# A change to a kernel

A Trainium2 kernel in raw Bass. Each change is traced through the code before it is run; then its result is given, and at the end why.

## The inputs

From the reference program:

~~~python
kernel_name = 'mk_adj_ffn_d2_adj_r2_249f7d'
~~~

The reference program's inputs, by name, type and shape:

~~~text
x: float32 [2048, 128]
adj: float32 [2048, 2048]
L0_gnn_gat_W: float32 [3, 128, 128]
L0_gnn_gat_a: float32 [3, 256, 1]
L0_gnn_edge_Wih: float32 [384, 128]
L0_gnn_edge_Whh: float32 [384, 128]
L0_gnn_edge_bih: float32 [384]
L0_gnn_edge_bhh: float32 [384]
L0_gnn_node_Wih: float32 [384, 128]
L0_gnn_node_Whh: float32 [384, 128]
L0_gnn_node_bih: float32 [384]
L0_gnn_node_bhh: float32 [384]
L0_ffn_W_fx: float32 [512, 128]
L0_ffn_b_fx: float32 [512]
L0_ffn_W_x: float32 [512, 128]
L0_ffn_b_x: float32 [512]
L0_ffn_W_slice: float32 [64, 64]
L0_ffn_b_slice: float32 [64]
L0_ffn_temperature: float32 [1, 8, 1, 1]
L0_ffn_hy_in_w: float32 [1168, 512]
L0_ffn_hy_conv_w: float32 [640, 3]
L0_ffn_hy_conv_b: float32 [640]
L0_ffn_hy_dt_bias: float32 [8]
L0_ffn_hy_A_log: float32 [8]
L0_ffn_hy_D: float32 [8]
L0_ffn_hy_fcD_w: float32 [8, 512]
L0_ffn_hy_norm_w: float32 [512]
L0_ffn_hy_out_w: float32 [512, 512]
L0_ffn_out_w: float32 [128, 512]
L0_ffn_out_b: float32 [128]
L1_gnn_H_v: float32 [128, 1]
L1_ffn_gamma: float32 [128]
L1_ffn_beta: float32 [128]
L1_ffn_Wr: float32 [128, 8]
L1_ffn_br: float32 [8]
L1_ffn_W1: float32 [8, 128, 256]
L1_ffn_b1: float32 [8, 256]
L1_ffn_W2: float32 [8, 256, 128]
L1_ffn_b2: float32 [8, 128]
~~~

## The kernel

This version passes the check below. Parts that the changes do not touch are left out, as marked.

~~~python
from contextlib import ExitStack
import numpy as np
import concourse.bass as bass
from concourse import mybir
ALU = mybir.AluOpType
ACT = mybir.ActivationFunctionType
AX = mybir.AxisListType
F32 = mybir.dt.float32
BF16 = mybir.dt.bfloat16
U8 = mybir.dt.uint8
P = 128
N = 2048
D = 128
NT = N // P
CH = 512
NC = N // CH
TC = CH // P
HEADS = 3
NS = 2 * HEADS
K = NT * HEADS
RING = 6
EPS = 1e-5
FLOOR = 1e30
NEG = 9e15
FAR = 3e38
GAT_ALPHA = 0.2
SLOPES = 8
G = 64
DI = 512
CB = DI // P
EXPERTS = 8
HID = 256
HC = HID // P
LOGIT_BANKS = (4, 5, 3)
def numbered(*names):
    return {name: n + 1 for n, name in enumerate(names)}
HY_PE = numbered("slice_w", "slice_b", "snorm", "tokens", "bcdt", "x", "decay", "z", "gram", "skip8", "x_rows", "skip",
                 "y", "power", "out", "value")
HY_DVE = numbered("bias_cols", "inv_temp", "slice_w", "slice_b", "snorm_eps", "snorm_inv", "tok_w", "snorm_n",
                  "tok_b0", "tok_b1", "tok0", "tok1", "dt_in", "dt_neg", "dt_nabs", "dt", "decay_rate", "decay_in",
                  "pad", "conv0", "conv1", "conv01", "conv2", "conv012", "conv_b", "weight_dt", "xbc", "x_twice",
                  "gram", "skip8", "weight", "z", "skip", "y", "yg", "sq", "rms", "yn", "ynw", "ot0", "ot1")
HY_ACT = numbered("rate", "dt_exp", "dt_ln", "decay_exp", "conv_sig", "z_sig", "x_rows", "rms_std", "value")
def reached(eng, sem, value):
    if isinstance(value, int) and value <= 0:
        return
    eng.wait_ge(sem, value)
def graph_block(nc: bass.Bass, a: dict, out: bass.AP):
    ctx = ExitStack()
    with ctx:
        def sb(name, shape, dt=F32):
            return ctx.enter_context(nc.sbuf_tensor(name, shape, dt))
        def sem(name):
            return ctx.enter_context(nc.semaphore(name))
        ps = ctx.enter_context(nc.psum_tensor("ps", [P, 8, CH], F32))
        ident = sb("ident", [P, P])
        noteye = sb("noteye", [P, P])
        eps_col = sb("eps_col", [P, 1])
        table_in = sb("table_in", [P, 1])
        xr = sb("xr", [P, NT, D])
        hrow = sb("hrow", [P, NT, D])
        hT = sb("hT", [P, N])
        nsT = sb("nsT", [P, N])
        hW = sb("hW", [P, NT, HEADS * D])
        eb = sb("eb", [P, NS, N])
        arow = sb("arow", [P, 2, N])
        nb = sb("nb", [P, N])
        mneg = sb("mneg", [P, N], U8)
        ring = sb("ring", [P, RING, N])
        pat = sb("pat", [P, 2, N])
        esT = hrow[:, :, :].rearrange("p t d -> p (t d)")
        def cutter(area, size):
            at = [0]
            def piece(n):
                at[0] += n
                assert at[0] <= size, at
                return area[:, at[0] - n:at[0]]
            return piece
        st6 = sb("st6", [P, NT * 6])[:, :].rearrange("p (t s) -> p t s", t=NT)
        mv = sb("mv", [P, NT * 2])[:, :].rearrange("p (t s) -> p t s", t=NT)
        std = sb("std", [P, NT])[:, :]
        rstd = sb("rstd", [P, NT])[:, :]
        gatWT = sb("gatWT", [P, HEADS * D])[:, :]
        gatA = sb("gatA", [P, NS])[:, :].rearrange("p (s h) -> p s h", s=2)
        wa = sb("wa", [P, NS])[:, :]
        WT = [sb(f"WT{k}", [P, 3 * D])[:, :] for k in range(4)]
        gb = sb("gb", [P, 12])[:, :].rearrange("p (k g) -> p k g", k=4)
        gbs = sb("gbs", [P, 6])[:, :].rearrange("p (k g) -> p k g", k=2)
        diag = sb("diag", [P, NT])[:, :]
# ... lines 90 to 96 left out
        NEG_SLOT = [s for s in range(3) if s != (NT - 1) % 3]
# ... lines 98 to 114 left out
        ZX = 2 * DI + 2 * G + 2 * SLOPES
# ... lines 116 to 148 left out
        PADW = G + 2
# ... lines 150 to 165 left out
        cute = cutter(nsT[:, D:N], N - D)
        wexp = [(cute(HID), cute(HC * D).rearrange("p (c d) -> p c d", c=HC)) for _ in range(2)]
        wr, hv, gamma, beta = cute(EXPERTS), cute(1), cute(1), cute(1)
        b1 = cute(EXPERTS * HC).rearrange("p (e c) -> p e c", e=EXPERTS)
        b2, br, prio = cute(D), cute(EXPERTS), cute(EXPERTS)
        hid = pat[:, :, 0:2 * CH].rearrange("p u (c n) -> p u c n", c=HC)
        cutr = cutter(nb, N)
        route, top, hot1, hot2, wfull = (cutr(NT * EXPERTS).rearrange("p (t e) -> p t e", t=NT) for _ in range(5))
        v1, v2, ky, ew, w1 = (cutr(NT) for _ in range(5))
        wT = eb[0:EXPERTS, 1, :]
        OUT_COUNT = 16 * NC
        ld_x = [sem(f"ld_x{q}") for q in range(NC)]
# ... lines 178 to 180 left out
        out_stored = sem("out_stored")
        ln_bn, ln_stats, ln_std, ln_rstd, ln_row, ln_tp, ln_hT = (
            sem("ln_" + s) for s in ("bn", "stats", "std", "rstd", "row", "tp", "hT"))
        aggregated = [0]
        wa_mm, wa_sb, u_mm, parts_ok = sem("wa_mm"), sem("wa_sb"), sem("u_mm"), sem("parts_ok")
# ... lines 186 to 212 left out
        row2_in = [sem(f"row2_in{u}") for u in range(2)]
        g_prod, g_mask, g_min, g_score, g_exp, g_tp, g_out, g_mm, g_den, x3_ok = (
            sem("g_" + x) for x in ("prod", "mask", "min", "score", "exp", "tp", "out", "mm", "den", "x3_ok"))
        r_mm, r_dlt, r_exp, r_w, r_tp, r_wT, b2_mm, b2_ok = (
            sem(x) for x in ("r_mm", "r_dlt", "r_exp", "r_w", "r_tp", "r_wT", "b2_mm", "b2_ok"))
        up_mm, gelu_ok, down_mm, acc_ok = sem("up_mm"), sem("gelu_ok"), sem("down_mm"), sem("acc_ok")
        HY_LOADS = ((in_wT, "in_wT"), (wfxT, "wfxT"), (bfx, "bfx"), (cw, "cw"), (cb, "cb"), (dtb, "dtb"), (alog, "alog"),
                    (m_rs, "m_rs"), (m_rt, "m_rt"), (m_st, "m_st"), (outb, "outb"), (fcDT, "fcDT"), (headsel, "headsel"),
                    (d_head, "d_head"),
                    (nwcol, "nwcol"), (outT, "outT"), (outwT, "outwT"))
        MOE_LOADS = ((wr, "Wr"), (hv, "hv"), (gamma, "gamma"), (beta, "beta"), (b1, "b1"), (b2[0:EXPERTS, :], "b2"),
                     (br, "br"), (prio, "prio"))
        loop_waits = sem("loop_waits")
        def waited(eng):
            eng.sem_inc(loop_waits, 1)
        block = ctx.enter_context(nc.Block())
        @block.sync
        def _(sp):
# ... lines 231 to 255 left out
            def rows(t, u, i):
                reached(sp, p_ready, 3 * (t - 1))
                sp.dma_start(arow[:, u, :], a["adj_t"][t, :, :] if isinstance(t, int) else
                             a["adj_t"][bass.ds(t, 1), :, :].rearrange("a p n -> (a p) n")).then_inc(row_in[u], 16)
            rows(0, 0, 0)
            rows(1, 1, 0)
# ... lines 262 to 280 left out
            def rows2(t, u, i):
                reached(sp, g_prod, t - 1)
                reached(sp, g_mask, t - 1)
                sp.dma_start(arow[:, u, :], a["adj_t"][t, :, :] if isinstance(t, int) else
                             a["adj_t"][bass.ds(t, 1), :, :].rearrange("a p n -> (a p) n")).then_inc(row2_in[u], 16)
            rows2(0, 0, 0)
            rows2(1, 1, 0)
            sp.wait_ge(x1_tp, NC)
            for to, name in MOE_LOADS:
                sp.dma_start(to, a[name]).then_inc(ld_moe, 16)
            def expert(e, u):
                reached(sp, down_mm, 4 * (e - 1))
                for to, name in ((wexp[u][0], "W1"), (wexp[u][1], "W2")):
                    src = a[name][e] if isinstance(e, int) else a[name][bass.ds(e, 1)].rearrange(
                        "a p n -> (a p) n" if name == "W1" else "a p c n -> (a p) c n")
                    sp.dma_start(to, src).then_inc(ld_exp[u], 16)
            expert(0, 0)
            expert(1, 1)
            with sp.Fori(1, NT // 2) as i:
                for u in range(2):
                    rows2(2 * i + u, u, i)
            with sp.Fori(1, EXPERTS // 2) as i:
                for u in range(2):
                    expert(2 * i + u, u)
            for q in range(NC):
                sp.wait_ge(acc_ok, NC * (EXPERTS - 1) + q + 1)
                sp.dma_start(out[q * CH:(q + 1) * CH, :].rearrange("(t p) d -> p t d", p=P),
                             xr[:, q * TC:(q + 1) * TC, :]).then_inc(out_stored, 16)
            sp.wait_ge(out_stored, 16 * NC)
        @block.scalar
        def _(act):
            def preload(function):
                act.activation(table_in[:, 0:1], eps_col[:, 0:1], function)
            def norm_std(n, q):
                cols = slice(q * TC, (q + 1) * TC)
                act.wait_ge(ln_stats, n * NC + q + 1)
                act.activation(std[:, cols], mv[:, cols, 1], ACT.Sqrt, bias=eps_col[:, 0:1]).then_inc(ln_std, 1)
            def norm_out(n, q, bank):
                act.wait_ge(ln_tp, n * NC + q + 1)
                scaled = {"scale": gamma, "bias": beta} if n == 3 else {}
                act.activation(hT[:, q * CH:(q + 1) * CH], ps[:, bank, :], ACT.Identity if n == 3 else ACT.Copy,
                               **scaled).then_inc(ln_hT, 1)
            def norm_T(n, banks):
                for q in range(NC):
                    norm_std(n, q)
                    norm_out(n, q, banks[q])
            for q in range(NC):
                norm_std(0, q)
                if q < 2:
                    norm_out(0, q, 4 + q)
            norm_out(0, 2, 6)
            norm_out(0, 3, 7)
            def hw_out(j):
                act.wait_ge(hw_mm, j + 1)
                act.activation(hW[:, j, :], ps[:, 1 + j % 3, 0:HEADS * D], ACT.Copy).then_inc(hw_sb, 1)
            act.wait_ge(aT_used, NT)
            for g in range(NC):
                act.activation(nsT[:, g * CH:(g + 1) * CH], ps[:, g, :], ACT.Copy).then_inc(ns_sb, 1)
            for j in range(NT // 2):
                hw_out(j)
            act.wait_ge(masks_used, NT)
            for g in range(NC):
                act.activation(mres[0:96, g * CH:(g + 1) * CH], ps[0:96, 4 + g, :], ACT.Copy).then_inc(mres_sb, 1)
            for j in range(NT // 2, NT):
                hw_out(j)
            def broadcast_out(q, g, mm, out_sb, n):
                act.wait_ge(mm, n + 1)
                act.activation(eb[:, q, g * CH:(g + 1) * CH], ps[:, g, :], ACT.Copy, scale=-1.0).then_inc(out_sb, 1)
# ... lines 349 to 355 left out
            def exps(i, kk):
                kk, i = (kk, i) if kk < 6 else (kk - 6, i + 1)
                k, s = 6 * i + kk, kk % RING
                reached(act, rd_ok, k - 5)
                act.wait_ge(s_ready, k + 1)
                act.activation(ring[:, s, :], ring[:, s, :], ACT.Exp, bias=mn[:, s:s + 1], scale=-1.0,
                               accum_out=den[:, s:s + 1]).then_inc(z_ready, 1)
            def gru(n):
                act.wait_ge(gbs_ok, 1)
                gt = gts[n]
                for q in range(NC):
# ... lines 367 to 369 left out
                    if q >= 2:
                        act.wait_ge(gru_out, c - 1)
                    act.activation(gr[u], ps[:, b, :], ACT.Sigmoid, bias=gbs[:, n, 0:1]).then_inc(gru_r, 1)
                    act.wait_ge(gru_mm, 4 * c + 2)
                    act.activation(gz[u], ps[:, b + 1, :], ACT.Sigmoid, bias=gbs[:, n, 1:2]).then_inc(gru_z, 1)
                    act.wait_ge(gru_t, c + 1)
                    act.activation(gt[u], gt[u], ACT.Tanh, bias=gb[:, 2 * n, 2:3]).then_inc(gru_n, 1)
                    if n == 0 and q == 1:
                        exps(0, 1)
                        exps(0, 2)
            exps(0, 0)
            gru(0)
            def evac(i, kk, first=False):
                k = 6 * i + kk
                for b in range(4):
                    if b == 0:
                        reached(act, mm_done, k - 1)
                    if first and kk == 1 and b == 0:
                        act.wait_ge(gru_out, NC)
                    act.wait_ge(tp_ready, 4 * k + b + 1)
                    act.activation(pat[:, kk % 2, b * CH:(b + 1) * CH], ps[:, b, :], ACT.Copy).then_inc(tp_out, 1)
            def es_out(t, u):
                act.wait_ge(es_tp, t + 1)
                waited(act)
                act.activation(esT[:, bass.ds(t * P, P)], ps[:, 6 + u, 0:P], ACT.Copy,
                               scale=1.0 / HEADS).then_inc(es_T, 1)
            def steps(i, first=False, last=False):
                for kk in range(6):
                    if kk % 3 == 0 and not first:
                        es_out(2 * i + kk // 3 - 2, kk // 3)
                    evac(i, kk, first)
                    if not (last and kk + 3 >= 6):
                        exps(i, kk + 3)
            steps(0, first=True)
# ... lines 404 to 418 left out
            def sw_out(t):
                act.wait_ge(sw_tp, t + 1)
                act.activation(swT[:, :, t * P:(t + 1) * P], ps[:, t % 2, :].rearrange("p (m n) -> p m n", m=CB),
                               ACT.Copy).then_inc(sw_T, 1)
            for t in range(NT):
                act.wait_ge(lg_sub, t + 1)
                act.activation(sw[t % 8], sw[t % 8], ACT.Exp).then_inc(lg_exp, 1)
                if t >= 3:
                    sw_out(t - 3)
            for t in range(NT - 3, NT):
                sw_out(t)
            def hyd(name, ins):
                ins.then_inc(hy_act, 1)
                act.wait_ge(hy_act, HY_ACT[name])
            act.wait_ge(ld_hy, 16 * len(HY_LOADS))
            hyd("rate", act.activation(rate, alog, ACT.Exp))
            act.wait_ge(hy_dve, HY_DVE["dt_nabs"])
            hyd("dt_exp", act.activation(dt_s[2], dt_s[1], ACT.Exp))
            hyd("dt_ln", act.activation(dt_s[3], dt_s[2], ACT.Ln, bias=1.0))
            preload(ACT.Exp)
            act.wait_ge(hy_pe, HY_PE["decay"])
            hyd("decay_exp", act.activation(dec, ps[:, 5, :].rearrange("p (h t) -> p h t", h=SLOPES), ACT.Exp))
            preload(ACT.Sigmoid)
            act.wait_ge(hy_dve, HY_DVE["conv_b"])
            hyd("conv_sig", act.activation(cvt, cva, ACT.Sigmoid))
# ... lines 444 to 446 left out
            hyd("x_rows", act.activation(x2, ps[:, 4, :], ACT.Copy))
            preload(ACT.Sqrt)
            act.wait_ge(hy_pe, HY_PE["power"])
            hyd("rms_std", act.activation(rms, ps[:, 2, 0:G], ACT.Sqrt, scale=1.0 / DI, bias=eps_col[:, 0:1]))
            act.wait_ge(hy_pe, HY_PE["value"])
            hyd("value", act.activation(val, ps[:, 4, :].rearrange("p (m d) -> p m d", m=CB), ACT.Copy))
            def scores_out(g):
                act.wait_ge(sc_mm, g + 1)
                act.activation(sbn[:, g * CH:(g + 1) * CH], ps[:, g, :], ACT.Copy, scale=-1.0).then_inc(sc_ok, 1)
# ... lines 456 to 463 left out
            def g_exps(i, kk):
                k = 4 * i + kk
                act.wait_ge(g_score, k + 1)
                reached(act, g_den, 2 * k - 7)
                act.activation(ring[:, kk % 4, :], ring[:, kk % 4, :], ACT.Exp, bias=mn[:, kk % 4:kk % 4 + 1], scale=-1.0,
                               accum_out=den[:, kk % 4:kk % 4 + 1]).then_inc(g_exp, 1)
            def g_evac(i, kk):
                k = 4 * i + kk
                for b in range(4):
                    if b == 0:
                        reached(act, g_mm, k - 1)
                    act.wait_ge(g_tp, 4 * k + b + 1)
                    act.activation(pat[:, kk % 2, b * CH:(b + 1) * CH], ps[:, b, :], ACT.Copy).then_inc(g_out, 1)
            def g_steps(i, last=False):
                for kk in range(4):
                    g_evac(i, kk)
                    if not (last and kk + 2 >= 4):
                        g_exps(i, kk + 2)
                    if last and kk == 1:
                        for q in range(NC - 1):
                            norm_std(3, q)
            g_exps(0, 0)
            g_exps(0, 1)
            g_steps(0)
            with act.Fori(1, NT // 4 - 1) as i:
                g_steps(i)
            g_steps(NT // 4 - 1, last=True)
            act.wait_ge(ld_moe, 16 * len(MOE_LOADS))
            for q in range(NC - 1):
                norm_out(3, q, 6 + q % 2)
            norm_std(3, NC - 1)
            preload(ACT.Exp)
            norm_out(3, NC - 1, 6 + (NC - 1) % 2)
            act.wait_ge(r_dlt, 1)
            act.activation(ew, v2, ACT.Exp).then_inc(r_exp, 1)
            def gelus(i, v, first=False):
                for q in range(NC):
                    st = 8 * i + 4 * v + q
                    if not (first and st < 2):
                        act.wait_ge(down_mm, st - 1)
                    for c in range(HC):
                        act.wait_ge(up_mm, HC * st + c + 1)
                        waited(act)
                        act.activation(hid[:, q % 2, c, :], ps[:, 2 * (q % 2) + c, :], ACT.Gelu,
                                       bias=b1[:, 2 * i + v, c:c + 1] if isinstance(i, int) else
                                       b1[:, bass.ds(2 * i + v, 1), c]).then_inc(gelu_ok, 1)
            def router_T(g):
                act.wait_ge(r_tp, g + 1)
                act.activation(wT[:, g * CH:(g + 1) * CH], ps[0:EXPERTS, 6 + g % 2, :], ACT.Copy).then_inc(r_wT, 1)
            gelus(0, 0, first=True)
            router_T(0)
            router_T(1)
            gelus(0, 1)
            router_T(2)
            router_T(3)
            gelus(1, 0)
            gelus(1, 1)
            with act.Fori(2, EXPERTS // 2) as i:
                gelus(i, 0)
                gelus(i, 1)
        @block.vector
        def _(dve):
            count = [0]
            def link(ins):
                count[0] += 1
                ins.then_inc(dve_seq, 1)
                dve.wait_ge(dve_seq, count[0])
            def stats(t):
                dve.bn_stats(st6[:, t, :], xr[:, t, :]).then_inc(ln_bn, 1)
            def aggregate(n, ts):
                dve.wait_ge(ln_bn, n * NT + ts[-1] + 1)
                for t in ts:
                    ins = dve.bn_aggr(mv[:, t, :], st6[:, t, :])
                ins.then_inc(ln_stats, 1)
            def finish(n, q):
                cols = slice(q * TC, (q + 1) * TC)
                dve.wait_ge(ln_std, n * NC + q + 1)
                dve.reciprocal(rstd[:, cols], std[:, cols]).then_inc(ln_rstd, 1)
                dve.wait_ge(ln_rstd, n * NC + q + 1)
                for t in range(q * TC, (q + 1) * TC):
                    dve.tensor_scalar((hrow if n < 3 else xrow)[:, t, :], xr[:, t, :], mv[:, t, 0:1], rstd[:, t:t + 1],
                                      ALU.subtract, ALU.mult).then_inc(ln_row, 1)
            def chunk(q):
                return range(q * TC, (q + 1) * TC)
            def without_diagonal(j):
                dve.wait_ge(aT_in[j % 3], 16 * (j // 3 + 1))
                blk = aT[j % 3][:, j * P:(j + 1) * P]
                dve.tensor_tensor(blk, blk, noteye[:, :], ALU.mult).then_inc(aT_diag, 1)
            dve.memset(eps_col[:, :], EPS)
            link(dve.memset(parts, 0.0))
            for q in range(NC + 1):
                if q < NC:
# ... lines 556 to 565 left out
            dve.memset(ones16[:, :], 1.0)
            link(dve.memset(b_rows, 0.0))
            dve.wait_ge(wa_mm, 1)
            dve.tensor_copy(wa, ps[:, 4, 0:NS]).then_inc(wa_sb, 1)
            swap = (slice(HEADS, NS), slice(0, HEADS))
            def part(c, src):
                dve.tensor_copy(parts[:, 0, :, 32 * c:32 * c + NS], src)
                dve.tensor_copy(parts[:, 1, :, 32 * c:32 * c + HEADS], src[:, :, swap[0]])
                return dve.tensor_copy(parts[:, 1, :, 32 * c + HEADS:32 * c + NS], src[:, :, swap[1]])
            def split():
                dve.wait_ge(u_mm, 1)
                dve.tensor_copy(uu[0], ps[:, 5, 0:NT * NS].rearrange("p (t q) -> p t q", t=NT)).then_inc(u_sb, 1)
                dve.wait_ge(u_sb, 1)
                link(part(0, uu[0]))
                link(dve.tensor_tensor(uu[1], uu[0], parts[:, 0, :, 0:NS], ALU.subtract))
                link(part(1, uu[1]))
                link(dve.tensor_tensor(uu[2], uu[1], parts[:, 0, :, 32:32 + NS], ALU.subtract))
                part(2, uu[2]).then_inc(parts_ok, 1)
            def masks_of(j):
                if j >= 3:
                    dve.wait_ge(masks_used, j - 2)
                dve.tensor_scalar(masks[:, j % 3, :], aT[j % 3], 0.0, None, ALU.is_gt)
                if j >= 1:
                    dve.wait_ge(masks_ok, j)
                dve.tensor_scalar(masks[:, 3, :], aT[j % 3], 0.0, 0.0, ALU.is_lt, ALU.add,
                                  accum_out=n_neg[:, j:j + 1]).then_inc(masks_ok, 1)
# ... lines 592 to 617 left out
            def leaky(q):
                if q < HEADS:
                    dve.wait_ge(bc_sb, NC * (q + 1))
                else:
                    dve.wait_ge(minus_sb, NC * (q - HEADS + 1))
                dve.scalar_tensor_tensor(eb[:, q, :], eb[:, q, :], GAT_ALPHA, eb[:, q, :],
                                         ALU.mult, ALU.min).then_inc(eb_ok, 1)
            dve.wait_ge(ld_gru, 96)
            dve.tensor_tensor(gbs, gb[:, 0:4:2, :], gb[:, 1:4:2, :], ALU.add).then_inc(gbs_ok, 1)
            def gru_start(n, q):
                gt, u, c, b = gts[n], q % 2, n * NC + q, GRU_BANK(q)
                dve.wait_ge(gru_r, c + 1)
                dve.wait_ge(gru_mm, 4 * c + 3)
                link(dve.scalar_tensor_tensor(gt[u], ps[:, b + 2, :], gb[:, 2 * n + 1, 2:3], gr[u],
                                              ALU.add, ALU.mult))
                dve.wait_ge(gru_mm, 4 * c + 4)
                dve.tensor_tensor(gt[u], gt[u], ps[:, b + 3, :], ALU.add).then_inc(gru_t, 1)
            def gru_end(n, q):
                gt, u, c = gts[n], q % 2, n * NC + q
                cols = slice(q * CH, (q + 1) * CH)
                dve.wait_ge(gru_n, c + 1)
                dve.wait_ge(gru_z, c + 1)
                link(dve.tensor_tensor(gr[u], hT[:, cols], gt[u], ALU.subtract))
                link(dve.tensor_tensor(gr[u], gr[u], gz[u], ALU.mult))
                if n == 0:
                    dve.tensor_tensor(nsT[:, cols], gr[u], gt[u], ALU.add).then_inc(gru_out, 1)
                else:
                    dve.wait_ge(gru_sum, q + 1)
                    dve.tensor_tensor(nsT[:, cols], nsT[:, cols], gr[u], ALU.add).then_inc(gru_out, 1)
            def tile_prep(i, u, negatives):
                t = 2 * i + u
                dve.wait_ge(row_in[u], 16 * (i + 1))
                blk = arow[:, u, bass.ds(t * P, P)]
                dve.tensor_tensor(blk, blk, noteye[:, :], ALU.mult).then_inc(row_free, 1)
                dve.wait_ge(row_free, t + 1)
                if negatives:
                    dve.tensor_scalar(mneg[:, :], arow[:, u, :], 0.0, None, ALU.is_lt)
                dve.tensor_scalar(nb[:, :], arow[:, u, :], 0.0, NEG, ALU.is_equal, ALU.mult).then_inc(prep, 1)
                dve.wait_ge(prep, t + 1)
            def score(i, kk, negatives):
                h, s, k = kk % 3, kk % RING, 6 * i + kk
                reached(dve, tp_ready, 4 * (k - 5))
                if negatives:
                    dve.tensor_copy(ring[:, s, :], eb[:, h, :]).then_inc(e_copied, 1)
                    dve.wait_ge(e_copied, k + 1)
                    waited(dve)
                    dve.copy_predicated(ring[:, s, :], mneg[:, :], eb[:, HEADS + h, :]).then_inc(picked, 1)
                    dve.wait_ge(picked, k + 1)
                waited(dve)
                dve.tensor_tensor_reduce(ring[:, s, :], ring[:, s, :] if negatives else eb[:, h, :], nb[:, :], 1.0, FAR,
                                         ALU.add, ALU.min, mn[:, s:s + 1]).then_inc(s_ready, 1)
            def combine(i, kk):
# ... lines 670 to 679 left out
                else:
                    dve.wait_ge(es_acc, k)
                    dve.scalar_tensor_tensor(esb[:, u, :], o, rden[:, s:s + 1], esb[:, u, :],
                                             ALU.mult, ALU.add).then_inc(es_acc, 1)
            def steps(i, negatives, first=False):
                for kk in range(6):
                    if not (first and kk < 5):
                        if kk % 3 == 0:
                            tile_prep(i, kk // 3, negatives)
                        score(i, kk, negatives)
                    if not (first and kk < 4):
                        combine(i, kk - 4)
# ... lines 692 to 728 left out
            def hyd(name, ins):
                ins.then_inc(hy_dve, 1)
                dve.wait_ge(hy_dve, HY_DVE[name])
            def first_residual(q):
                dve.wait_ge(x1_tp, q + 1)
                for t in chunk(q):
                    dve.scalar_tensor_tensor(xr[:, t, :], ps[:, GRU_BANK(q) + 3, (t % TC) * P:(t % TC + 1) * P],
                                             diag[:, t:t + 1], xr[:, t, :], ALU.mult, ALU.add).then_inc(x1_ok, 1)
                dve.wait_ge(x1_ok, (q + 1) * TC)
                for t in chunk(q):
                    stats(t)
                aggregate(1, chunk(q))
# ... lines 741 to 783 left out
            dve.wait_ge(ld_hy, 16 * len(HY_LOADS))
            link(dve.memset(xp, 0.0))
            link(dve.memset(xs, 0.0))
            link(dve.memset(bd, 0.0))
            dve.wait_ge(hy_pe, HY_PE["snorm"])
            snorm = ps[:, 7, :]
# ... lines 790 to 805 left out
            hyd("dt_nabs", dve.tensor_tensor(dt_s[1], dt_s[1], dt_s[0], ALU.min))
            link(dve.tensor_copy(xp[0:64, CB:6, 2:PADW], ps[0:64, 2, 0:2 * G].rearrange("p (k g) -> p k g", k=2)))
            dve.wait_ge(hy_act, HY_ACT["dt_ln"])
            hyd("dt", dve.scalar_tensor_tensor(dt_s[4], dt_s[0], 0.0, dt_s[3], ALU.max, ALU.add))
# ... lines 810 to 870 left out
            def g_scores(i, kk):
                kk, i = (kk, i) if kk < 4 else (kk - 4, i + 1)
                k, u, s = 4 * i + kk, kk % 2, kk % 4
                if not (isinstance(k, int) and k == 0):
                    dve.wait_ge(row2_in[u], 16 * (2 * i + kk // 2 + 1))
                    dve.tensor_scalar(nb[:, :], arow[:, u, :], 0.0, FLOOR, ALU.is_equal, ALU.mult).then_inc(g_mask, 1)
                dve.wait_ge(g_mask, k + 1)
                dve.wait_ge(g_prod, k + 1)
                waited(dve)
                dve.tensor_tensor_reduce(ring[:, s, :], ring[:, s, :], nb[:, :], 1.0, FAR, ALU.add, ALU.min,
                                         mn[:, s:s + 1]).then_inc(g_min, 1)
                dve.wait_ge(g_min, k + 1)
                dve.tensor_scalar(mn[:, s:s + 1], mn[:, s:s + 1], FLOOR / 2, None, ALU.min).then_inc(g_score, 1)
            def g_combine(i, kk):
# ... lines 885 to 891 left out
                dve.wait_ge(g_mm, k + 1)
                x = xr[:, k, :] if isinstance(k, int) else xr[:, bass.ds(k, 1), :].rearrange("p a d -> p (a d)")
                dve.scalar_tensor_tensor(x, ps[:, 4 + kk % 2, 0:D], rden[:, s:s + 1], x,
                                         ALU.mult, ALU.add).then_inc(x3_ok, 1)
                dve.wait_ge(x3_ok, k + 1)
                st = st6[:, k, :] if isinstance(k, int) else st6[:, bass.ds(k, 1), :].rearrange("p a d -> p (a d)")
                dve.bn_stats(st, x).then_inc(ln_bn, 1)
            def g_steps(i, first=False, last=False):
                for kk in range(4):
                    if not (last and kk + 3 >= 4):
                        g_scores(i, kk + 3)
                    if not (first and kk < 1):
                        g_combine(i, kk - 1)
                    if last and kk == 0:
                        for q in range(NC - 1):
                            aggregate(3, chunk(q))
                    if last and kk == 2:
                        finish(3, 0)
                        finish(3, 1)
                    if last and kk == 3:
                        finish(3, 2)
            for kk in range(3):
                g_scores(0, kk)
            g_steps(0, first=True)
            with dve.Fori(1, NT // 4 - 1) as i:
                g_steps(i)
            g_steps(NT // 4 - 1, last=True)
            g_combine(NT // 4 - 1, 3)
            aggregate(3, chunk(NC - 1))
            finish(3, NC - 1)
            by_node = lambda v: v.unsqueeze(2).broadcast_to([P, NT, EXPERTS])
            by_expert = lambda v: v.unsqueeze(1).broadcast_to([P, NT, EXPERTS])
            dve.wait_ge(r_mm, NC)
            link(dve.tensor_tensor(route, ps[:, 4, 0:NT * EXPERTS].rearrange("p (t e) -> p t e", t=NT), by_expert(br), ALU.add))
            for v, hot in ((v1, hot1), (v2, hot2)):
                link(dve.tensor_reduce(v, route, AX.X, ALU.max))
                link(dve.tensor_tensor(top, route, by_node(v), ALU.is_equal))
                link(dve.tensor_tensor(top, top, by_expert(prio), ALU.mult))
                link(dve.tensor_reduce(ky, top, AX.X, ALU.max))
                link(dve.tensor_tensor(hot, top, by_node(ky), ALU.is_equal))
                if hot is hot1:
                    link(dve.scalar_tensor_tensor(route, hot, -FAR, route, ALU.mult, ALU.add))
            dve.tensor_tensor(v2, v2, v1, ALU.subtract).then_inc(r_dlt, 1)
            dve.wait_ge(r_exp, 1)
            link(dve.tensor_scalar(w1, ew, 1.0, None, ALU.add))
            link(dve.reciprocal(w1, w1))
            link(dve.tensor_tensor(ew, ew, w1, ALU.mult))
            link(dve.tensor_tensor(hot1, hot1, by_node(w1), ALU.mult))
            link(dve.tensor_tensor(hot2, hot2, by_node(ew), ALU.mult))
            dve.tensor_tensor(wfull, hot1, hot2, ALU.add).then_inc(r_w, 1)
            def add_b2(g):
                dve.wait_ge(acc_ok, 8 * (g // 2 + 1))
                dve.wait_ge(b2_mm, g + 1)
                rows_ = xr[:, g * TC:(g + 1) * TC, :]
                dve.tensor_tensor(rows_, ps[:, 6 + g % 2, :].rearrange("p (t d) -> p t d", t=TC), rows_,
                                  ALU.add).then_inc(b2_ok, 1)
            def add_expert(i, v):
                for q in range(NC):
                    st = 8 * i + 4 * v + q
                    dve.wait_ge(down_mm, st + 1)
                    for j in range(TC):
                        t = q * TC + j
                        w = wfull[:, t, 2 * i + v:2 * i + v + 1] if isinstance(i, int) else wfull[:, t, bass.ds(2 * i + v, 1)]
                        ins = dve.scalar_tensor_tensor(xr[:, t, :], ps[:, 4 + q % 2, j * P:(j + 1) * P], w, xr[:, t, :],
                                                       ALU.mult, ALU.add)
                    ins.then_inc(acc_ok, 1)
            dve.wait_ge(r_w, 1)
            add_expert(0, 0)
            add_expert(0, 1)
# ... lines 961 to 967 left out
            dve.wait_ge(b2_ok, 4)
            with dve.Fori(2, EXPERTS // 2) as i:
                add_expert(i, 0)
                add_expert(i, 1)
        @block.gpsimd
        def _(pool):
            def weigh(i, kk):
                kk, i = (kk, i) if kk < 6 else (kk - 6, i + 1)
                s, k = kk % RING, 6 * i + kk
                pool.wait_ge(z_ready, k + 1)
                pool.tensor_tensor(ring[:, s, :], ring[:, s, :], arow[:, kk // 3, :], ALU.mult).then_inc(p_ready, 1)
            def steps(i, last=False):
                for kk in range(6):
                    if not (last and kk + 2 >= 6):
                        weigh(i, kk + 2)
            weigh(0, 0)
# ... lines 984 to 993 left out
            def pool_link(ins):
                pool_count[0] += 1
                ins.then_inc(pool_seq, 1)
                pool.wait_ge(pool_seq, pool_count[0])
# ... lines 998 to 1007 left out
            def slice_sum(t):
                pool.wait_ge(sw_ok, t + 1)
                if t == 0:
                    pool.tensor_copy(swsum, sw[0]).then_inc(sw_sum, 1)
                else:
                    pool.wait_ge(sw_sum, t)
                    pool.tensor_tensor(swsum, swsum, sw[t % 8], ALU.add).then_inc(sw_sum, 1)
# ... lines 1015 to 1025 left out
            def product(i, kk):
                kk, i = (kk, i) if kk < 4 else (kk - 4, i + 1)
                k, u, s = 4 * i + kk, kk % 2, kk % 4
                pool.wait_ge(row2_in[u], 16 * (2 * i + kk // 2 + 1))
                reached(pool, g_tp, 4 * (k - 3))
                pool.tensor_tensor(ring[:, s, :], arow[:, u, :], sbn, ALU.mult).then_inc(g_prod, 1)
# ... lines 1032 to 1039 left out
        def _(pe):
            def norm_turn(n, q, bank):
                for t in range(q * TC, (q + 1) * TC):
                    pe.wait_ge(ln_row, n * NT + t + 1)
                    ins = pe.transpose(ps[:, bank, (t % TC) * P:(t % TC + 1) * P], (hrow if n < 3 else xrow)[:, t, :], ident[:, :])
                ins.then_inc(ln_tp, 1)
            def norm_T(n, banks):
                for q in range(NC):
                    norm_turn(n, q, banks[q])
            pe.wait_ge(ld_c, 32)
            def neighbour_sums(j):
                pe.wait_ge(aT_diag, j + 1)
                pe.wait_ge(ln_row, j + 1)
                for g in range(NC):
                    cols = slice(g * CH, (g + 1) * CH)
                    ins = pe.matmul(ps[:, g, :], hrow[:, j, :], aT[j % 3][:, cols],
                                    start=(j == 0), stop=(j == NT - 1))
                ins.then_inc(aT_used, 1)
# ... lines 1058 to 1062 left out
            pe.wait_ge(ld_gat, 32)
            pe.wait_ge(ln_hT, 1)
            for h in range(HEADS):
                ins = pe.matmul(ps[:, 4, h:NS:HEADS], gatWT[:, h * D:(h + 1) * D], gatA[:, :, h], start=True, stop=True)
            ins.then_inc(wa_mm, 1)
            pe.wait_ge(wa_sb, 1)
            pe.wait_ge(ln_hT, NC)
            for t in range(NT):
                ins = pe.matmul(ps[:, 5, t * NS:(t + 1) * NS], hT[:, t * P:(t + 1) * P], wa, start=True, stop=True)
            ins.then_inc(u_mm, 1)
            neighbour_sums(1)
            def masked_sums(m):
                pe.wait_ge(masks_ok, m + 1)
                if m == 0:
                    pe.wait_ge(parts_ok, 1)
                for g in range(NC):
                    ins = pe.matmul(ps[0:96, 4 + g, :], parts[:, 0, m, :], masks[:, m % 3, g * CH:(g + 1) * CH],
                                    start=(m == 0), stop=(m == NT - 1))
                ins.then_inc(masks_used, 1)
            for j in range(2, NT + 1):
                if j < NT:
                    neighbour_sums(j)
                if j >= 2 and j - 2 < NT - 1:
                    masked_sums(j - 2)
            def h_w(j):
                if j < 3:
                    pe.wait_ge(ns_sb, j + 2)
                else:
                    pe.wait_ge(hw_sb, j - 2)
                pe.matmul(ps[:, 1 + j % 3, 0:HEADS * D], hT[:, j * P:(j + 1) * P], gatW,
                          start=True, stop=True).then_inc(hw_mm, 1)
            def broadcast(q, g, mm):
                pe.matmul(ps[:, g, :], sel[0:96, q, :], mres[0:96, g * CH:(g + 1) * CH],
                          start=True, stop=True).then_inc(mm, 1)
# ... lines 1097 to 1129 left out
            def gru(n, srcT):
                for q in range(NC):
# ... lines 1132 to 1146 left out
                    for gate in range(2):
                        w = slice(gate * D, (gate + 1) * D)
                        pe.matmul(ps[:, b + gate, :], WT[2 * n][:, w], srcT[:, cols],
                                  start=False, stop=True).then_inc(gru_mm, 1)
                    w = slice(2 * D, 3 * D)
                    pe.matmul(ps[:, b + 2, :], WT[2 * n + 1][:, w], hT[:, cols], start=True, stop=True).then_inc(gru_mm, 1)
                    if n == 1 and q >= 2:
                        pe.wait_ge(x1_ok, (q - 1) * TC)
# ... lines 1155 to 1159 left out
            def rows_turn(q):
                pe.wait_ge(gru_out, NC + q + 1)
                for t in range(q * TC, (q + 1) * TC):
                    ins = pe.transpose(ps[:, GRU_BANK(q) + 3, (t % TC) * P:(t % TC + 1) * P],
                                       nsT[:, t * P:(t + 1) * P], ident[:, :])
                ins.then_inc(x1_tp, 1)
            def slice_weights():
                pe.wait_ge(ld_slice, 80)
                pe.wait_ge(gru_z, 2 * NC - 1)
                for h in range(SLOPES):
                    ins = pe.matmul(ps[:, 0, h * G:(h + 1) * G], wx[0:64, h, :], wsT[0:64, :], start=True, stop=True)
                ins.then_inc(hy_pe, 1)
                pe.wait_ge(hy_dve, HY_DVE["bias_cols"])
                for h in range(SLOPES):
                    ins = pe.matmul(ps[:, 1, h * G:(h + 1) * G], bx_cols[0:64, h, :], wsT[0:64, :], start=True, stop=True)
                ins.then_inc(hy_pe, 1)
            gru(0, nsT)
            def turn(i, kk):
                kk, i = (kk, i) if kk < 6 else (kk - 6, i + 1)
                s, k = kk % RING, 6 * i + kk
                pe.wait_ge(p_ready, k + 1)
                for b in range(4):
                    reached(pe, tp_out, 4 * (k - 1) + b + 1)
                    for j in range(4):
                        c = (4 * b + j) * P
                        ins = pe.transpose(ps[:, b, j * P:(j + 1) * P], ring[:, s, c:c + P], ident[:, :])
                    ins.then_inc(tp_ready, 1)
            def attend(i, kk):
                h, k = kk % 3, 6 * i + kk
                pe.wait_ge(tp_out, 4 * (k + 1))
                reached(pe, es_acc, k - 1)
                for j in range(NT):
                    ins = pe.matmul(ps[:, 4 + kk % 2, 0:D], pat[:, kk % 2, j * P:(j + 1) * P],
                                    hW[:, j, h * D:(h + 1) * D], start=(j == 0), stop=(j == NT - 1))
                ins.then_inc(mm_done, 1)
            def es_turn(t, u):
                pe.wait_ge(es_acc, 3 * (t + 1))
                reached(pe, es_T, t - 1)
                pe.transpose(ps[:, 6 + u, 0:P], esb[:, u, :], ident[:, :]).then_inc(es_tp, 1)
            def steps(i, first=False, last=False):
                for kk in range(6):
                    if kk % 3 == 2 and not (first and kk == 2):
                        es_turn(2 * i + kk // 3 - 1, 1 - kk // 3)
                    if not (last and kk == 5):
                        turn(i, kk + 1)
                    attend(i, kk)
# ... lines 1206 to 1218 left out
            def logits(t):
                if t == 0:
                    pe.wait_ge(b_rows_ok, 3)
                if t % TC == 0:
                    pe.wait_ge(ln_hT, NC + t // TC + 1)
                if t == 2:
                    pe.wait_ge(ln_hT, NC + 2)
                if t >= 3:
                    pe.wait_ge(lg_sub, t - 2)
                pe.matmul(ps[:, LOGIT_BANKS[t % 3], :], ones16[0:96, :], b_rows[0:96, :], start=True, stop=False)
                pe.matmul(ps[:, LOGIT_BANKS[t % 3], :], hT[:, t * P:(t + 1) * P], w_slice, start=False, stop=True).then_inc(lg_mm, 1)
            def gather(t):
                pe.wait_ge(sw_ok, t + 1)
                if t == 0:
                    pe.wait_ge(ln_hT, 2 * NC)
                pe.matmul(ps[:, 6, :], hrow[:, t, :], sw[t % 8], start=(t == 0), stop=(t == NT - 1))
                if t >= 2:
                    pe.wait_ge(sw_T, t - 1)
                for m in range(CB):
                    ins = pe.transpose(ps[:, t % 2, m * P:(m + 1) * P], sw[t % 8][:, m * P:(m + 1) * P], ident[:, :])
                ins.then_inc(sw_tp, 1)
# ... lines 1240 to 1255 left out
            def project(o, w_of, x_of):
                for k in range(CB):
                    ins = pe.matmul(o, w_of(k), x_of(k), start=(k == 0), stop=(k == CB - 1))
                return ins
# ... lines 1260 to 1305 left out
            def node_scores(g):
                pe.wait_ge(hv_ok, 1)
                pe.wait_ge(ln_hT, 2 * NC + g + 1)
                pe.matmul(ps[:, g, :], hv_cols, hT[:, g * CH:(g + 1) * CH], start=True, stop=True).then_inc(sc_mm, 1)
            for t in range(NT):
                for m in range(CB):
# ... lines 1312 to 1322 left out
            def g_turn(i, kk):
                kk, i = (kk, i) if kk < 4 else (kk - 4, i + 1)
                k = 4 * i + kk
                pe.wait_ge(g_exp, k + 1)
                for b in range(4):
                    if isinstance(k, int) and k == 0:
                        pe.wait_ge(sc_ok, NC)
                    reached(pe, g_out, 4 * (k - 1) + b + 1)
                    for j in range(4):
                        c = (4 * b + j) * P
                        ins = pe.transpose(ps[:, b, j * P:(j + 1) * P], ring[:, kk, c:c + P], ident[:, :])
                    ins.then_inc(g_tp, 1)
            def g_attend(i, kk):
                k = 4 * i + kk
                pe.wait_ge(g_out, 4 * (k + 1))
                reached(pe, x3_ok, k - 1)
                for j in range(NT):
                    ins = pe.matmul(ps[:, 4 + kk % 2, 0:D], pat[:, kk % 2, j * P:(j + 1) * P], hrow[:, j, :],
                                    start=(j == 0), stop=(j == NT - 1))
                ins.then_inc(g_mm, 1)
            def g_steps(i, last=False):
                for kk in range(4):
                    if not (last and kk + 1 >= 4):
                        g_turn(i, kk + 1)
                    g_attend(i, kk)
                    if last and kk == 2:
                        norm_turn(3, 0, 6)
                        norm_turn(3, 1, 7)
            g_turn(0, 0)
            g_steps(0)
            with pe.Fori(1, NT // 4 - 1) as i:
                g_steps(i)
            g_steps(NT // 4 - 1, last=True)
            def router_logits(q):
                pe.wait_ge(ln_hT, 3 * NC + q + 1)
                for t in range(q * TC, (q + 1) * TC):
                    ins = pe.matmul(ps[:, 4, t * EXPERTS:(t + 1) * EXPERTS], hT[:, t * P:(t + 1) * P], wr,
                                    start=True, stop=True)
                ins.then_inc(r_mm, 1)
            def router_turn(g):
                reached(pe, r_wT, g - 1)
                for t in range(g * TC, (g + 1) * TC):
                    ins = pe.transpose(ps[0:EXPERTS, 6 + g % 2, (t % TC) * P:(t % TC + 1) * P], wfull[:, t, :], ident[:, :])
                ins.then_inc(r_tp, 1)
            def second_bias(g):
                pe.wait_ge(r_wT, NC)
                reached(pe, b2_ok, g - 1)
                for t in range(g * TC, (g + 1) * TC):
                    ins = pe.matmul(ps[:, 6 + g % 2, (t % TC) * P:(t % TC + 1) * P], wT[:, t * P:(t + 1) * P],
                                    b2[0:EXPERTS, :], start=True, stop=True)
                ins.then_inc(b2_mm, 1)
            def up(i, v, q, first=False):
                st = 8 * i + 4 * v + q
                if q == 0:
                    pe.wait_ge(ld_exp[v], 32 * (i + 1))
                for c in range(HC):
                    if not (first and st < 2):
                        pe.wait_ge(gelu_ok, HC * (st - 2) + c + 1)
                    pe.matmul(ps[:, 2 * (q % 2) + c, :], wexp[v][0][:, c * P:(c + 1) * P], hT[:, q * CH:(q + 1) * CH],
                              start=True, stop=True).then_inc(up_mm, 1)
            def down(i, v, q, first=False):
                v, i, q = (v, i, q) if q >= 0 else (1 - v, i - (1 - v), q + NC)
                st = 8 * i + 4 * v + q
                pe.wait_ge(gelu_ok, HC * (st + 1))
                if first and st < 2:
                    pe.wait_ge(r_w, 1)
                else:
                    pe.wait_ge(acc_ok, st - 1)
                for j in range(TC):
                    for c in range(HC):
                        ins = pe.matmul(ps[:, 4 + q % 2, j * P:(j + 1) * P], hid[:, q % 2, c, j * P:(j + 1) * P],
                                        wexp[v][1][:, c, :], start=(c == 0), stop=(c == HC - 1))
                ins.then_inc(down_mm, 1)
            def expert(i, v, first=False):
                for q in range(NC):
                    up(i, v, q, first)
                    down(i, v, q - 1, first)
            pe.wait_ge(ln_hT, 3 * NC + 1)
            norm_turn(3, 2, 6)
            router_logits(0)
            router_logits(1)
            up(0, 0, 0, first=True)
            up(0, 0, 1, first=True)
            router_logits(2)
            norm_turn(3, 3, 7)
            router_logits(3)
            for q in range(2, NC):
                down(0, 0, q - 2, first=True)
                up(0, 0, q, first=True)
            down(0, 0, 2, first=True)
            router_turn(0)
            router_turn(1)
            expert(0, 1, first=True)
            router_turn(2)
            router_turn(3)
            second_bias(0)
            second_bias(1)
            expert(1, 0)
            expert(1, 1)
            second_bias(2)
            second_bias(3)
            with pe.Fori(2, EXPERTS // 2) as i:
                expert(i, 0)
                expert(i, 1)
            down(EXPERTS // 2 - 1, 1, NC - 1)
def GRU_BANK(q):
    return 0 if q % 2 == 0 else 4
def lay_out(inputs):
    c = np.ascontiguousarray
    i = {k: np.asarray(v) for k, v in inputs.items()}
    adj = i["adj"]
    T = lambda w: c(w.T)
    o = {"x": c(i["x"]), "adjT": c(adj.T), "adj_t": c(adj.reshape(NT, P, N)),
# ... lines 1436 to 1444 left out
    W = i["L0_gnn_gat_W"]
# ... lines 1446 to 1488 left out
    o["gamma"], o["beta"] = c(i[e + "gamma"][:, None]), c(i[e + "beta"][:, None])
    o["Wr"], o["br"] = c(i[e + "Wr"]), across(i[e + "br"], P)
    o["prio"] = across(np.arange(EXPERTS, 0, -1).astype(np.float32), P)
    o["b1"] = c(i[e + "b1"].reshape(EXPERTS, HC, P).transpose(2, 0, 1))
    o["b2"] = c(i[e + "b2"])
    o["W1"] = c(i[e + "W1"])
    o["W2"] = c(i[e + "W2"].reshape(EXPERTS, HC, P, D).transpose(0, 2, 1, 3))
    return o
def kernel(**inputs):
    import concourse.bacc as _bacc
    from concourse.bass_utils import run_bass_kernel_spmd as _run
    nc = _bacc.Bacc("TRN2", target_bir_lowering=False, num_devices=1)
    arrays, args = {}, {}
    for name, a in lay_out(inputs).items():
        arrays[f"in_{name}"] = a
        args[name] = nc.dram_tensor(f"in_{name}", a.shape, mybir.dt.from_np(a.dtype), kind="ExternalInput").ap()
    out = nc.dram_tensor("out_0", (N, D), F32, kind="ExternalOutput").ap()
    graph_block(nc, args, out)
    r = _run(nc, [arrays], core_ids=[0])
    return r.results[0]["out_0"]
~~~

## The check

Each version is built for the chip and then run in the instruction-level simulator with its race detector on. The run must end, and the outputs must be finite and agree with the reference within bounds. A version can fail by a data race, a semaphore race, a deadlock, NaN or inf, wrong values, a read of memory that it has not written, or a refusal by the build. The simulator fills memory that was never written with NaN and refuses most reads of bytes that still belong to an earlier tile.

## Change 1, to the kernel above

~~~diff
--- before.py
+++ after.py
@@ -492,25 +492,31 @@
             for q in range(NC - 1):
                 norm_out(3, q, 6 + q % 2)
             norm_std(3, NC - 1)
-            preload(ACT.Exp)
+            preload(ACT.Gelu)
             norm_out(3, NC - 1, 6 + (NC - 1) % 2)
-            act.wait_ge(r_dlt, 1)
-            act.activation(ew, v2, ACT.Exp).then_inc(r_exp, 1)
-            def gelus(i, v, first=False):
+            def gelu(i, v, q, first=False):
+                st = 8 * i + 4 * v + q
+                if not (first and st < 2):
+                    act.wait_ge(down_mm, st - 1)
+                for c in range(HC):
+                    act.wait_ge(up_mm, HC * st + c + 1)
+                    waited(act)
+                    act.activation(hid[:, q % 2, c, :], ps[:, 2 * (q % 2) + c, :], ACT.Gelu,
+                                   bias=b1[:, 2 * i + v, c:c + 1] if isinstance(i, int) else
+                                   b1[:, bass.ds(2 * i + v, 1), c]).then_inc(gelu_ok, 1)
+            def gelus(i, v):
                 for q in range(NC):
-                    st = 8 * i + 4 * v + q
-                    if not (first and st < 2):
-                        act.wait_ge(down_mm, st - 1)
-                    for c in range(HC):
-                        act.wait_ge(up_mm, HC * st + c + 1)
-                        waited(act)
-                        act.activation(hid[:, q % 2, c, :], ps[:, 2 * (q % 2) + c, :], ACT.Gelu,
-                                       bias=b1[:, 2 * i + v, c:c + 1] if isinstance(i, int) else
-                                       b1[:, bass.ds(2 * i + v, 1), c]).then_inc(gelu_ok, 1)
+                    gelu(i, v, q)
             def router_T(g):
                 act.wait_ge(r_tp, g + 1)
                 act.activation(wT[:, g * CH:(g + 1) * CH], ps[0:EXPERTS, 6 + g % 2, :], ACT.Copy).then_inc(r_wT, 1)
-            gelus(0, 0, first=True)
+            gelu(0, 0, 0, first=True)
+            gelu(0, 0, 1, first=True)
+            preload(ACT.Exp)
+            act.wait_ge(r_dlt, 1)
+            act.activation(ew, v2, ACT.Exp).then_inc(r_exp, 1)
+            gelu(0, 0, 2)
+            gelu(0, 0, 3)
             router_T(0)
             router_T(1)
             gelus(0, 1)
@@ -922,7 +928,7 @@
             by_node = lambda v: v.unsqueeze(2).broadcast_to([P, NT, EXPERTS])
             by_expert = lambda v: v.unsqueeze(1).broadcast_to([P, NT, EXPERTS])
             dve.wait_ge(r_mm, NC)
-            link(dve.tensor_tensor(route, ps[:, 4, 0:NT * EXPERTS].rearrange("p (t e) -> p t e", t=NT), by_expert(br), ALU.add))
+            link(dve.tensor_tensor(route, ps[:, 6, 0:NT * EXPERTS].rearrange("p (t e) -> p t e", t=NT), by_expert(br), ALU.add))
             for v, hot in ((v1, hot1), (v2, hot2)):
                 link(dve.tensor_reduce(v, route, AX.X, ALU.max))
                 link(dve.tensor_tensor(top, route, by_node(v), ALU.is_equal))
@@ -1356,10 +1362,11 @@
             def router_logits(q):
                 pe.wait_ge(ln_hT, 3 * NC + q + 1)
                 for t in range(q * TC, (q + 1) * TC):
-                    ins = pe.matmul(ps[:, 4, t * EXPERTS:(t + 1) * EXPERTS], hT[:, t * P:(t + 1) * P], wr,
+                    ins = pe.matmul(ps[:, 6, t * EXPERTS:(t + 1) * EXPERTS], hT[:, t * P:(t + 1) * P], wr,
                                     start=True, stop=True)
                 ins.then_inc(r_mm, 1)
             def router_turn(g):
+                pe.wait_ge(r_w, 1)
                 reached(pe, r_wT, g - 1)
                 for t in range(g * TC, (g + 1) * TC):
                     ins = pe.transpose(ps[0:EXPERTS, 6 + g % 2, (t % TC) * P:(t % TC + 1) * P], wfull[:, t, :], ident[:, :])
@@ -1385,7 +1392,7 @@
                 st = 8 * i + 4 * v + q
                 pe.wait_ge(gelu_ok, HC * (st + 1))
                 if first and st < 2:
-                    pe.wait_ge(r_w, 1)
+                    pe.wait_ge(x3_ok, NT)
                 else:
                     pe.wait_ge(acc_ok, st - 1)
                 for j in range(TC):
@@ -1399,10 +1406,11 @@
                     down(i, v, q - 1, first)
             pe.wait_ge(ln_hT, 3 * NC + 1)
             norm_turn(3, 2, 6)
+            up(0, 0, 0, first=True)
+            up(0, 0, 1, first=True)
+            pe.wait_ge(ln_hT, 3 * NC + 3)
             router_logits(0)
             router_logits(1)
-            up(0, 0, 0, first=True)
-            up(0, 0, 1, first=True)
             router_logits(2)
             norm_turn(3, 3, 7)
             router_logits(3)
~~~

### Trace

1. The diff, in order.
 - ACT: `preload(ACT.Exp)` before the last `norm_out` becomes `preload(ACT.Gelu)`; touches `table_in`, `eps_col`.
 - ACT: `gelus` is split into `gelu(i, v, q, first)` plus a loop; same `hid`, banks 0 to 3, `down_mm`, `up_mm`, `gelu_ok`.
 - ACT: the wait on `r_dlt` and the Exp of `v2` into `ew` (`r_exp`) move after the gelus of steps 0 and 1.
 - DVE: `route` reads bank 6 in place of bank 4.
 - PE: `router_logits` writes bank 6, columns 0 to 127.
 - PE: `router_turn` gains `pe.wait_ge(r_w, 1)`.
 - PE: the first two `down` calls wait `x3_ok` at NT in place of `r_w` at 1.
 - PE: `up(0, 0, 0)` and `up(0, 0, 1)` move ahead of `router_logits(0)`; `pe.wait_ge(ln_hT, 3 * NC + 3)` is added behind them.

2. The preload. `act.activation(table_in[:, 0:1], eps_col[:, 0:1], function)` reads the 1e-5 column that DVE set at the start and writes a scratch column that only ACT touches in the printed lines. Gelu of 1e-5 is finite. The Trainium skill, in its page on ScalarE activation LUTs, puts table loading under the compiler back end, so the order Gelu, Exp, Gelu costs loads and not values.

3. ACT order and the moved Exp. ACT now runs: gelu step 0 (`up_mm` 1, 2), gelu step 1 (`up_mm` 3, 4), Exp after `r_dlt` 1, then gelu step 2 (`down_mm` 1) and step 3 (`down_mm` 2). Can this cycle? `r_dlt` needs `r_mm` at 4, which needs `router_logits(3)`, which needs `ln_hT` 16. That comes from `norm_out(3, 3, 7)`, ahead of all gelus on ACT. PE issues both ups before the logits, so `up_mm` reaches 4 without ACT gelus. No cycle there. The Exp still reads `v2` after `r_dlt` and DVE reads `ew` after `r_exp`.

4. Later PE trips. `down(0, 0, 0)` waits `gelu_ok` 2 and `x3_ok` 16; `up(0, 0, 2)` waits `gelu_ok` 1 and 2; `down(0, 0, 1)` waits `gelu_ok` 4; `up(0, 0, 3)` waits 3 and 4. `down(0, 0, 2)` waits `gelu_ok` 6 and `acc_ok` 1. `acc_ok` 1 needs `r_w`, which needs `r_exp`, which ACT gives without any down. `gelu_ok` 6 needs `down_mm` 1, already issued. For a middle trip, `down` at step 9 waits `gelu_ok` 20 and `acc_ok` 8 as before. The last trip, step 31, waits `gelu_ok` 64 and `acc_ok` 30, also unchanged. No deadlock appears.

5. Banks 4 and 5 under the first downs. The previous readers are the node attention results: `dve.scalar_tensor_tensor(x, ps[:, 4 + kk % 2, 0:D], ...)` with `.then_inc(x3_ok, 1)`, one increment per k, 16 in all. Does `x3_ok` 16 cover both banks? k=14 read bank 4 and k=15 read bank 5, and the count is full only after k=15. The logits no longer live in bank 4, so the old `r_w` guard is not needed there. Part of `g_combine` is left out, but its printed tail holds these lines.

6. Bank 6 as the logit bank. `norm_turn(3, 2, 6)` writes it and ACT's `norm_out(3, 2, 6)` reads it, giving `ln_hT` 12 + 2 + 1 = 15. The new wait is `3 * NC + 3` = 15, so `router_logits(0)` overwrites bank 6 after that read. ACT can reach it: it needs `ln_tp` 15, which `norm_turn(3, 2, 6)` raises before the wait. Logits take 16 × 8 = 128 columns, inside the 512 of the bank, and each matmul is a complete group, so `start=True` bit clearing loses no partial sum.

7. The next writer of bank 6 is `router_turn(0)`. DVE reads `ps[:, 6, 0:NT * EXPERTS]` into `route`, with a `link` behind it, long before `.then_inc(r_w, 1)`. The added `pe.wait_ge(r_w, 1)` therefore orders the transposes behind the read, and also behind the writing of `wfull`. Bank 7 in `router_turn(1)` follows `norm_out(3, 3, 7)`, since `router_logits(3)` waited `ln_hT` 16. `norm_turn(3, 3, 7)` itself follows the wait for 15, above the 14 that frees bank 7.

8. The moved ups, output side. Steps 0 and 1 write banks 0, 1 and banks 2, 3. ACT's last reads of those banks are the evacuations of k=15; `g_attend` for k=15 waited `g_out` 64, so they are complete. `hid` lies over `pat`, last read by that same attend; ACT's gelu waits `up_mm` from later PE matmuls. The Trainium skill's TensorE page states that matmuls start and complete in program order, so those reads have ended.

9. The moved ups, input side. `up` reads `hT[:, q * CH:(q + 1) * CH]`. For q=0 that is columns 0 to 511, written by `norm_out(3, 0, 6)`, count 13. `pe.wait_ge(ln_hT, 3 * NC + 1)` is 13, so q=0 is covered. For q=1 it is columns 512 to 1023, written by `norm_out(3, 1, 7)`, count 14. Does anything bring PE to 14 before `up(0, 0, 1)`?

10. Formerly `router_logits(1)` stood ahead of it with `pe.wait_ge(ln_hT, 3 * NC + q + 1)` = 14. Now PE issues: wait 13, `norm_turn(3, 2, 6)`, `up(0, 0, 0)`, `up(0, 0, 1)`, wait 15. Inside `up`, q=1 skips the `ld_exp` wait, and `first and st < 2` skips the `gelu_ok` wait, so it has no wait at all.

11. Could an indirect edge give 14? `norm_turn(3, 2, 6)` waits `ln_row` 57 to 60. Those come from `finish(3, 2)`, which waits `ln_std` 15 from `norm_std(3, 2)`. ACT issues that in its last `g_steps` at kk == 1, ahead of `norm_out(3, 0)` and `norm_out(3, 1)`, so it proves nothing about them. `ld_exp[0]` 32 comes from SP loads tied to earlier work. `ln_tp` 14 only lets ACT begin the write. No edge closes it.

12. So ACT's write of `hT[:, 512:1024]`, started only after the write that gives 13, and PE's two reads of the same bytes in `up(0, 0, 1)` are unordered. Four transposes and two matmuls sit between, which is timing and not order. Read early, the columns still hold an older `hT`, finite but wrong; the race itself exists on every schedule.

13. Weighing: the bank move, the Exp move, the `x3_ok` guard and the `r_w` wait all hold in the printed lines. The lost `ln_hT` 14 ahead of `up(0, 0, 1)` does not. With the race detector on, the forecast is a data race on `hT` between ACT and PE. Wrong values would only be a consequence of it on an unlucky schedule.

Verdict before the run: it fails with a data race (chance of passing: 4 in 100).

### Result

The version failed with a data race.

~~~text
RaceCondition: Single-core race (core 0)
READ(hT) without proper synchronization with prior op WRITE(hT) which is Activation instruction #476, but this READ is only synchronized with Activation instructions through #475.
Prior Instruction I-1177 : ACT Activation wait:S[ln_tp]>=14 out=[dt.float32@hT_set+512:[[2048, 128], [1, 512]]] in=[dt.float32@ps_set+3584:[[4096, 128], [1, 512]], dt.float32@nsT_set+1162:[[2048, 128], [1, 1]], dt.float32@nsT_set+1161:[[2048, 128], [1, 1]], 0] func=ActivationFunctionType.Identity  update:S[ln_hT]++1
Current Instruction I-6169 :  PE Matmult out=[dt.float32@ps_set+1024:[[4096, 128], [1, 512]]] in=[dt.float32@hT_set+512:[[2048, 128], [1, 512]], dt.float32@nsT_set+128:[[2048, 128], [1, 128]]] start_tensor_calc=True stop_tensor_calc=True tile_size=(128, 128) tile_position=(0, 0)  update:S[up_mm]++1
~~~

## Trying a fix

Steps 9 to 12 found it: Activation #476 is `norm_out(3, 1, 7)`, waiting `ln_tp` 14 and writing `hT` from column 512. I-6169 is the c = 0 matmul of `up(0, 0, 1)`, bank 2, synchronized only through #475. The repair must give PE `ln_hT` 14 ahead of `up(0, 0, 1)`; here the wait goes between the two moved ups.

~~~diff
--- before.py
+++ after.py
@@ -1408,4 +1408,5 @@
             norm_turn(3, 2, 6)
             up(0, 0, 0, first=True)
+            pe.wait_ge(ln_hT, 3 * NC + 2)
             up(0, 0, 1, first=True)
             pe.wait_ge(ln_hT, 3 * NC + 3)
~~~

Count 14 is raised by the write of columns 512 to 1023, so both matmuls of `up(0, 0, 1)` then follow it. ACT reaches that write with `ln_tp` 14, which PE raised in its last `g_steps`, and needs no up for it, so no cycle arises. `up(0, 0, 2)` and `up(0, 0, 3)` stand behind the wait for 16. The remaining risk is a second fault in left-out lines or in the move of the logits to bank 6. Chance of passing: 92 in 100.

The patched version failed with a data race.

~~~text
RaceCondition: Single-core race (core 0)
WRITE(table_in) without proper synchronization with prior op WRITE(table_in) which is Activation instruction #479, but this WRITE is only synchronized with Activation instructions through #478.
Prior Instruction I-1182 : ACT Activation out=[dt.float32@table_in_set:[[1, 128], [1, 1]]] in=[dt.float32@eps_col_set:[[1, 128], [1, 1]], 0, 1, 0] func=ActivationFunctionType.Gelu 
Current Instruction I-1197 : ACT Activation out=[dt.float32@table_in_set:[[1, 128], [1, 1]]] in=[dt.float32@eps_col_set:[[1, 128], [1, 1]], 0, 1, 0] func=ActivationFunctionType.Exp 
Prior Instruction Traceback:
  File 
~~~

### A second try, on top of the first

The first fault is gone: the run no longer stops on `hT`, and a second fault that it hid now shows. I-1182, Activation #479, is `preload(ACT.Gelu)`; I-1197 is the new `preload(ACT.Exp)` behind the gelus of steps 0 and 1. Both write `table_in[:, 0:1]`. ACT is known complete only through #478, which is `norm_std(3, NC - 1)`, and #480 is `norm_out(3, NC - 1, ...)`. Between the preloads ACT waits `ln_tp` 16 and `up_mm` 1 to 4; PE raises the latter before it waits for `ln_hT` 16. A repair that keeps both writes in this column needs completion of #479 before the second write. The preload carries no increment, but #480 behind it raises `ln_hT` to 16, so ACT can wait for that. Moving the preload behind `r_dlt` would also order it, but would put it directly before the Exp that it prepares. Step 2 judged the preloads by values alone.

~~~diff
--- before.py
+++ after.py
@@ -513,4 +513,5 @@
             gelu(0, 0, 0, first=True)
             gelu(0, 0, 1, first=True)
+            act.wait_ge(ln_hT, 4 * NC)
             preload(ACT.Exp)
             act.wait_ge(r_dlt, 1)
~~~

`ln_hT` 16 is the increment of #480, issued behind #479 on the same engine, so the wait should carry ACT's completed count past the Gelu preload. ACT has issued that `norm_out` before the wait, and its `ln_tp` 16 needs no gelu, so nothing cycles. The risk is that the detector does not count #479 through #480, though its wording, through #478, suggests that it does, or that a third race stands behind this one. Chance of passing: 88 in 100.

The patched version passed the check.

The last run confirms that both races are gone and that the ACT wait for `ln_hT` 16 covers the Gelu preload ahead of `norm_out(3, NC - 1, ...)`; the patched version was not run on a chip. Both waits cure their faults and keep the whole change. The first forecast placed the remaining risk elsewhere than in the preloads.

## Why change 1 failed

The rule for `hT` is that the count waited for must include the producing write. Before the change, the wait in `router_logits(1)` stood ahead of both ups and supplied it. A chip could be harmed by its loss: the Trainium skill's architecture page says that engines run in parallel and synchronize only through semaphores, so PE may read older or partly replaced columns. How often that happens is not run.

The second fault falls under the same rule on one engine, here ACT: two ACT writes of the same bytes need a completion between them, and issue order on ACT does not supply it for the race detector. Here a write on ACT without an increment is covered by a wait for the increment of a later ACT instruction, as the run with the second patch shows. Before the change this stretch held a single preload, the last one, so no second write of `table_in` followed it. The printed lines never read that column, and both preloads write it for the sake of the table alone, so this race threatens no output value that they show. The second wait puts a completion between the two writes, as the check demands, and changes no such value.

The trace in hindsight. The forecast was right about the first stop, and steps 9 to 12 decided it. Recounted, `ln_row` 57 to 60, `ln_std` 15, `gelu_ok` 20 and 64, and `acc_ok` 8 and 30 all agree. Step 5 rested partly on `g_combine`, of which lines are left out. The trace missed the second race: step 2 asked about the values and the table loads of the preloads, not whether the Gelu and Exp preloads, which write one column, are ordered with each other, and step 13 named `hT` alone. Step 1 leaves the added `preload(ACT.Exp)` out of its list of what moved or came in on ACT, and step 13 is too wide where it says that the Exp move holds: the preload that came with it is the second write. The patched version passed with the bank 6 logits, the `x3_ok` guard, the `r_w` wait and the moved Exp in place, so the check found no fault in them together; no run tested any of them alone. That older columns would give wrong values, as step 12 says, is not run.

To carry over. When a consumer is moved ahead of another call on its engine, list the semaphore waits inside the call it jumps over, and check for each index of the moved consumer that a wait for at least the needed count, or another edge that implies it, still precedes it. When a change adds a second write, on ACT, to a scratch place, check that some wait or explicit drain between the two implies that the first write is complete, even when both run on ACT.
